# A change to a kernel

A Trainium2 kernel in raw Bass. Each change is traced through the code before it is run; then its result is given, and at the end why.

## The inputs

From the reference program:

~~~python
kernel_name = 'mk_adaln_d1_jaxref_r2_e56152'
_drawn_inputs = setup_inputs
def setup_inputs(seed: int=0):
    np.random.seed(seed)
    _w = jnp.asarray
    def _L0_attn_setup():
        import jax, jax.numpy as jnp
        import numpy as np
        EPS = 1e-12
        key = jax.random.key(seed)
        k1, k2 = jax.random.split(key)
        b, n, d = (4, 2048, 512)
        x = jax.random.normal(k1, (b, n, d), dtype=jnp.float32)
        W_qkva = jax.random.normal(k2, (3 * d, d), dtype=jnp.float32) * 0.02
        gamma = jnp.ones((d,), dtype=jnp.float32)
        return {'x': x, 'W_qkva': W_qkva, 'gamma': gamma}
    _L0_attn_in = _L0_attn_setup()
    def _L0_ffn_setup():
        import jax, jax.numpy as jnp
        import numpy as np
        BLOCK = 16
        _GRID = jnp.array([0.0, 0.5, 1.0, 1.5, 2.0, 3.0, 4.0, 6.0], dtype=jnp.float32)
        _MID = jnp.array([0.25, 0.75, 1.25, 1.75, 2.5, 3.5, 5.0], dtype=jnp.float32)
        def fp4_quant_dequant(x):
            shape = x.shape
            xb = x.reshape(shape[:-1] + (shape[-1] // BLOCK, BLOCK))
            scale = jnp.max(jnp.abs(xb), axis=-1, keepdims=True) / 6.0
            scale = jnp.maximum(scale, jnp.float32(1e-12))
            xn = xb / scale
            idx = jnp.searchsorted(_MID, jnp.abs(xn))
            q = _GRID[idx] * jnp.sign(xn) * scale
            return q.reshape(shape)
        def fp4_linear(x, w):
            xq = fp4_quant_dequant(x)
            wq = fp4_quant_dequant(w)
            return jnp.einsum('bsk,nk->bsn', xq, wq)
        key = jax.random.key(seed)
        k1, k2, k3, k4 = jax.random.split(key, 4)
        H, I = (512, 1408)
        x = jax.random.normal(k1, (4, 2048, H), dtype=jnp.float32)
        w_gate = jax.random.normal(k2, (I, H), dtype=jnp.float32) * 0.02
        w_up = jax.random.normal(k3, (I, H), dtype=jnp.float32) * 0.02
        w_down = jax.random.normal(k4, (H, I), dtype=jnp.float32) * 0.02
        return {'x': x, 'w_gate': w_gate, 'w_up': w_up, 'w_down': w_down}
    _L0_ffn_in = _L0_ffn_setup()
    _L0_c = _w((lambda *s: np.random.randn(*s).astype(np.float32) * 0.05)(2, 512))
    _L0_wmod = _w((lambda *s: np.random.randn(*s).astype(np.float32) * 0.05)(512, 6 * 512) * 512 ** (-0.5))
    _d = {'L0_attn_x': _L0_attn_in['x'], 'L0_attn_W_qkva': _L0_attn_in['W_qkva'], 'L0_attn_gamma': _L0_attn_in['gamma'], 'L0_ffn_w_gate': _L0_ffn_in['w_gate'], 'L0_ffn_w_up': _L0_ffn_in['w_up'], 'L0_ffn_w_down': _L0_ffn_in['w_down'], 'L0_c': _L0_c, 'L0_wmod': _L0_wmod}
    _x0 = _d['L0_attn_x']
    _d['L0_attn_x'] = jax.random.normal(jax.random.fold_in(jax.random.key(seed), 1), (2, 4096, 512), dtype=_x0.dtype)
    del _x0
    return _d
def setup_inputs(seed=0):
    import zlib
    import numpy as np
    out = dict(_drawn_inputs(seed))
    spreads = {'L0_attn_gamma': (1.0, 0.6)}
    factors = {'L0_ffn_w_gate': 2.689}
    for name, (base, spread) in spreads.items():
        noise = np.random.default_rng([zlib.crc32(name.encode()), seed]).standard_normal(out[name].shape)
        drawn = base * np.exp(spread * noise) if base else spread * noise
        out[name] = jnp.asarray(drawn.astype(out[name].dtype))
    for name, factor in factors.items():
        out[name] = (out[name] * factor).astype(out[name].dtype)
    return out
~~~

## The kernel

This version passes the check below. Parts that the changes do not touch are left out, as marked.

~~~python
from contextlib import ExitStack
import concourse.bass as bass
from concourse import mybir
ALU = mybir.AluOpType
ACT = mybir.ActivationFunctionType
AX = mybir.AxisListType
F32 = mybir.dt.float32
F16 = mybir.dt.float16
BF16 = mybir.dt.bfloat16
I32 = mybir.dt.int32
U16 = mybir.dt.uint16
P = 128
LN_EPS = 1e-5
NORM_EPS = 1e-12
SCALE_EPS = 1e-12
BLOCK = 16
EXPONENT = 0x7F800000
U_BITS = 10
X_BITS = 14
H_BITS = 12
MAGIC = 1.5 * 2.0 ** 22
UNDER_ONE = 1.0 - 2.0 ** -22
TO_STEP = 2.0 ** 22
def adaln_block_kernel(nc, x, w_qkva, gamma, w_gate, w_up, w_down, c, w_mod, out):
    B, S, D = x.shape
    F = w_gate.shape[0]
    KD = D // P
    KF = F // P
    GT = 512
    NJ = GT // P
    NG = S // GT
    NT = S // P
    CH = D // P
    NQ = 3 * CH
    CHUNKS = [(s, min(GT, F - s)) for s in range(0, F, GT)]
    NC = len(CHUNKS)
    NBX, NBF = D // BLOCK, F // BLOCK
    ARENA = 24576
    assert D == GT and F % P == 0 and NC == 3 and NG % 2 == 0 and NT % 2 == 0
    x1_dram = nc.dram_tensor("x1_scratch", (B, S, D), F32, kind="Internal").ap()
    mod_dram = nc.dram_tensor("modulation_scratch", (3, B, D), F32, kind="Internal").ap()
# ... lines 42 to 45 left out
    with ExitStack() as ctx:
        def sb(name, shape, dt=F32):
            return ctx.enter_context(nc.sbuf_tensor(name, shape, dt))
        def sem(name):
            return ctx.enter_context(nc.semaphore(name))
# ... lines 51 to 60 left out
        NV = (B + 1) * KD
# ... lines 62 to 72 left out
        arena = sb("arena", [P, ARENA])
        used = [0]
        def view(n):
            used[0] += n
            assert used[0] <= ARENA, used[0]
            return arena[:, used[0] - n:used[0]]
        bank = [ctx.enter_context(nc.psum_tensor(f"bank{n}", [P, 512], F32)) for n in range(8)]
        def wait(eng, s, value):
            if not (isinstance(value, int) and value <= 0):
                eng.wait_ge(s, value)
        def groups(body):
            for b in range(B):
                for g in range(NG):
                    body(b * NG + g, g % 2, b, g == 0, g == NG - 1)
# ... lines 87 to 98 left out
        SLOT = (1, 0, 2, 4, 3, 5)
# ... lines 100 to 171 left out
        NGA = B * NG
        q_bank, t_bank = bank[0:2], bank[6:8]
        kv_banks, a_banks = (bank[2], bank[3], bank[7]), (bank[4], bank[5], bank[6])
        TWO_BANKS = 2 * CH
        def turn_of(n):
            return n % 2 if n < TWO_BANKS else (n - TWO_BANKS) % 3
        def kv_bank(i, m):
            return kv_banks[turn_of(CH * i + m)]
        def a_bank(i, m):
            return a_banks[turn_of(CH * i + m)]
        def bank_free(n):
            return n - 1 if n < TWO_BANKS + 2 else 0 if n == TWO_BANKS + 2 else n - 2
        WARM = 3
        ROWS = ((4, one_cb, 1.0), (3, sbb, 0.0), (5, gb, 0.0))
        NROW = len(ROWS)
        ROW_BANK = (t_bank[0], t_bank[1], t_bank[0])
        WQ_TILES = [(part, k) for part in (2, 1, 0) for k in range(KD)]
        WQ_BANKS = [bank[n] for n in (5, 6, 7, 4, 1, 0, 6, 7, 1, 0, 6, 7)]
        WQ_AFTER = (0, 0, 0, 0, 0, 0, 2, 3, 5, 6, 7, 8)
        MIX_ROWS = ((1, 0, one_ca, 1.0, bank[0]), (0, 0, sa, 0.0, bank[1]), (1, 1, one_ca, 1.0, bank[3]),
                    (0, 1, sa, 0.0, bank[2]))
        NWQ = len(WQ_TILES)
        def gamma_scale(part):
            return col("gamma_a", KD) if part == 2 else gamma_col
        def wmod_part(part):
            return wmod[:, SLOT.index(part)]
        def mod_row(part):
            return wmod_part(part)[0:B, 0, :]
        def keep_row(eng, n, kept):
            eng.dma_start(mod_dram[n], mod_row(ROWS[n][0])).then_inc(kept, 16)
        def spread_row(eng, n, loaded):
            eng.dma_start(ROWS[n][1][:, :, :], mod_dram[n].unsqueeze(0).broadcast_to([P, B, D])).then_inc(loaded, 16)
        ga_row = mod_row(2)
        def wait_uT(eng, i):
            if i == 0:
                eng.wait_ge(u0_loaded, 16 * NJ)
            elif i > 0:
                eng.wait_ge(uT_loaded[i % 2], 16 * NJ * ((i + 1) // 2))
        W_TURNS = 4
        NW = KF + CH
        assert NW == NGA - 1
        W_AT = {0: ((1, 1), (1, 2), (1, 2), (1, 3), (1, 3)), 1: ((2, 0), (2, 1), (2, 1), (2, 2), (2, 2)),
                2: ((3, -1), (3, 0), (3, 0), (3, 1), (3, 1)), NW - 1: ((NW, -1), (NW, -1), (NW, 0), (NW, 1), (NW, 1))}
        NORMALISE, STEP, ROUND, HIGH, LOW = range(5)
        def weight_at(w, step):
            return W_AT.get(w, ((w, 3), (w + 1, 0), (w + 1, 0), (w + 1, 1), (w + 1, 1)))[step]
        def weights_near(i):
            return range(max(0, i - 1), min(NW, i + 1))
        def kind_of(w):
            return "gate, up" if w < KF else "down"
# ... lines 222 to 227 left out
        def w_width(w):
            return 2 * D if kind_of(w) == "gate, up" else F
# ... lines 230 to 250 left out
        BN, MEAN, VAR, RSTD, MR, SMAX, TWO_P, PH, DSC, HK = (slice(0, 6), slice(6, 7), slice(7, 8), slice(8, 9),
                                                         slice(9, 10), slice(10, 11), slice(11, 12), slice(12, 13),
                                                         slice(13, 14), slice(14, 15))
        NTA = B * NT
        LAST = NTA - 1
        H_PARTS = ((0, 2 * GT), (2 * GT, F))
# ... lines 257 to 262 left out
        last_loaded, last_x2_ready = [[sem(f"last_{h}_loaded{n}") for h in ("hi", "lo")] for n in range(2)], sem("last_x2_ready")
        f_bn_ready, f_mv_ready, f_var_ready = sem("f_bn_ready"), sem("f_mv_ready"), sem("f_var_ready")
        f_rstd_ready, f_mr_ready, f_shift_ready = sem("f_rstd_ready"), sem("f_mr_ready"), sem("f_shift_ready")
        f_xhat_ready, f_cb_ready, f_adaln_ready = sem("f_xhat_ready"), sem("f_cb_ready"), sem("f_adaln_ready")
# ... lines 267 to 278 left out
        with nc.Block() as block:
            @block.sync
            def _(sp):
# ... lines 282 to 287 left out
                def load_modulation(part):
                    sp.dma_start(wmod_part(part), w_mod_part[part]).then_inc(wmod_loaded[part], 16)
                def load_maximum(raw, src, w):
                    sp.dma_start(raw.rearrange("p (n k) -> p n k", k=src.shape[1]),
                                 src.rearrange("(n p) k -> p n k", p=P)).then_inc(raw_loaded[w], 16)
                def load_halves(part):
                    for ks, loaded in ((slice(0, KD // 2), first_half_loaded[part]), (slice(KD // 2, KD), wmod_loaded[part])):
                        sp.dma_start(wmod_part(part)[:, ks], w_mod_part[part][:, ks]).then_inc(loaded, 16)
# ... lines 296 to 326 left out
                def load_residual_group(i):
                    wait(sp, x1_stored, 16 * i)
                    sp.dma_start(xr, x_group[i]).then_inc(xr_loaded, 16)
# ... lines 330 to 336 left out
                def load_normalised(i, p):
                    sp.wait_ge(f_xhat_ready, i - 1)
                    sp.dma_start(xn_in[p], x1_tile[i]).then_inc(x_in_loaded[p], 16)
# ... lines 340 to 362 left out
                def load_group(i):
                    if i < NGA:
                        sp.wait_ge(ssq_ready, NJ * (i - 1))
                        sp.dma_start(xs[i % 2], x_group[i]).then_inc(xs_loaded[i % 2], 16)
# ... lines 367 to 373 left out
                def group(i, p, b, first, last):
# ... lines 375 to 382 left out
                    if i > 1:
                        load_residual_group(i - 1)
                    if i < NGA - 1:
                        turn_u(i + 1, 1 - p)
                        if i == NGA - 2:
                            sp.wait_ge(ssq_ready, NJ * NGA)
                            for t in range(2):
                                sp.dma_start(xn_in[t], x1_tile[t]).then_inc(x_in_loaded[t], 16)
# ... lines 391 to 417 left out
                def load_residual(i, p):
                    wait(sp, x2_ready, i - 1)
                    sp.dma_start(x_res[p], x1_tile[i]).then_inc(x_res_loaded[p], 16)
                def store(i, p):
                    sp.wait_ge(x2_ready, i + 1)
                    sp.dma_start(out_tile[i], gated[p]).then_inc(out_stored[p], 16)
# ... lines 424 to 435 left out
                groups(group)
                turn_mix(NGA - 1)
                load_residual_group(NGA - 1)
                load_normalised(4, 0)
                turn_x(2, 0)
# ... lines 441 to 445 left out
                load_residual(1, 1)
                sp.wait_ge(x1_ready, NJ * NGA)
                sp.dma_start(x1_group[NGA - 1], xr).then_inc(x1_stored, 16)
                for t in range(1, 3):
                    slot(t, t % 2)
                sp.wait_ge(x1_stored, 16 * NGA)
                with sp.Fori(3, NTA - 7, 2) as i:
                    slot(i, 1)
# ... lines 454 to 466 left out
            def _(pool):
# ... lines 468 to 489 left out
                    pool.wait_ge(ssq_ready, NJ * (i + 1))
                    pool.tensor_tensor(spare[:, 0:1], spare[:, 1:2], spare[:, 2:3], ALU.mult)
                    pool.tensor_scalar(rnorm[:, p, :], ssq[:, p, :], NORM_EPS ** 2, None, ALU.max).then_inc(ssq_kept, 1)
                    pool.wait_ge(ssq_kept, i + 1)
                    pool.tensor_tensor(rnorm[:, p, :], rnorm[:, p, :], minus_half[:, 0:NJ], ALU.pow).then_inc(pow_ready, 1)
                    pool.wait_ge(pow_ready, i + 1)
                    pool.tensor_tensor(spare[:, 0:1], spare[:, 1:2], spare[:, 2:3], ALU.mult)
                    pool.tensor_scalar(rnorm[:, p, :], rnorm[:, p, :], float(D) ** 0.5 * 2.0 ** U_BITS, None,
                                       ALU.mult).then_inc(rnorm_ready, 1)
                shifts(0, 0)
                adaln(0, 0, 0)
                shifts(1, 1)
                def w_scales(w):
                    pool.wait_ge(w_r_ready, w + 1)
                    if kind_of(w) == "gate, up":
                        s = w_s[:, 0:2 * NBX].rearrange("p (w n) -> p w n", w=2)
                        k = col("w_minus_k", 3)[:, 0:2].unsqueeze(2).broadcast_to([P, 2, NBX])
                    else:
                        s, k = w_s, col("w_minus_k", 3)[:, 2:3].broadcast_to([P, NBF])
                    pool.tensor_tensor(s, s, k, ALU.mult).then_inc(w_sn_ready, 1)
                def w_dequantise(w):
                    n = w_width(w)
                    pool.wait_ge(w_n_ready, w + 1)
                    pool.wait_ge(w_sn_ready, w + 1)
                    t = w_raw[:, 0:n].rearrange("p (b k) -> p b k", k=BLOCK)
                    pool.tensor_tensor(t, t, w_s[:, 0:n // BLOCK].unsqueeze(2).broadcast_to([P, n // BLOCK, BLOCK]),
                                       ALU.mult).then_inc(w_dq_ready, 1)
                def add_x(i, js):
                    for j in js:
                        if j == 0:
                            pool.wait_ge(xr_loaded, 16 * (i + 1))
                        pool.wait_ge(mix_joined, NJ * i + j + 1)
                        pool.tensor_tensor(xr[:, j, :], mix_rows[j % 2], xr[:, j, :], ALU.add).then_inc(x1_ready, 1)
                def group(i, p, b, first, last):
                    if i < NGA - 1:
                        adaln(i + 1, 1 - p, b + last)
                    if i + 2 < NGA:
                        shifts(i + 2, p)
                    if i == 1:
                        add_x(0, range(NJ))
                        pool.wait_ge(wk_ready, 1)
                    for w in weights_near(i):
                        if weight_at(w, ROUND)[0] == i and w < NW - 1:
                            w_scales(w)
                            w_dequantise(w)
                    if 1 < i < NGA - 1:
                        add_x(i - 1, range(NJ))
                groups(group)
                def ffn_shifts(i, p):
                    st = fst[:, p, :]
                    pool.wait_ge(f_mv_ready, i + 1)
                    pool.tensor_tensor(st[:, RSTD], st[:, VAR], ln_eps[:, 0:1], ALU.add).then_inc(f_var_ready, 1)
                    pool.wait_ge(f_var_ready, i + 1)
                    pool.tensor_tensor(st[:, RSTD], st[:, RSTD], minus_half[:, 0:1], ALU.pow).then_inc(f_rstd_ready, 1)
                    pool.wait_ge(f_rstd_ready, i + 1)
                    pool.tensor_tensor(st[:, MR], st[:, MEAN], st[:, RSTD], ALU.mult).then_inc(f_mr_ready, 1)
                    pool.wait_ge(f_mr_ready, i + 1)
                    pool.tensor_tensor(st[:, MR], st[:, MR], minus_one[:, 0:1], ALU.mult).then_inc(f_shift_ready, 1)
                def ffn_adaln(i, p, b):
                    pool.wait_ge(f_xhat_ready, i + 1)
                    pool.tensor_tensor(xn[p], xn[p], one_cb[:, b, :], ALU.mult).then_inc(f_cb_ready, 1)
                    pool.wait_ge(f_cb_ready, i + 1)
                    pool.tensor_tensor(xn[p], xn[p], sbb[:, b, :], ALU.add).then_inc(f_adaln_ready, 1)
                def xq(i, p, b):
                    pool.wait_ge(xq_scale_ready, i + 1)
                    pool.tensor_tensor(sn_x[p], s_x[p], col("x_minus_k", B)[:, b:b + 1].broadcast_to([P, NBX]),
                                       ALU.mult).then_inc(xq_minus_scale_ready, 1)
                    pool.wait_ge(xq_minus_scale_ready, i + 1)
                    pool.wait_ge(xq_grid_ready, i + 1)
                    pool.tensor_tensor(xn[p].rearrange("p (b k) -> p b k", k=BLOCK),
                                       xn[p].rearrange("p (b k) -> p b k", k=BLOCK),
                                       sn_x[p].unsqueeze(2).broadcast_to([P, NBX, BLOCK]), ALU.mult).then_inc(xq_ready, 1)
                def h_scales(i, p):
                    pool.wait_ge(hq_two_over_p_ready, i + 1)
                    wait(pool, hq_ready, i - 1)
                    pool.tensor_tensor(fst[:, p, HK], fst[:, p, TWO_P], h_minus[:, 0:1], ALU.mult).then_inc(hq_factor_ready, 1)
                    pool.wait_ge(hq_factor_ready, i + 1)
                    pool.tensor_tensor(sn_h[p], s_h[p], fst[:, p, HK].broadcast_to([P, NBF]),
                                       ALU.mult).then_inc(hq_minus_scale_ready, 1)
                    pool.wait_ge(hq_p_ready, i + 1)
                    wait(pool, gated_ready, i - 1)
                    pool.tensor_tensor(fst[:, p, DSC], fst[:, p, PH], col("down_scale"), ALU.mult).then_inc(down_scale_ready, 1)
                def ffn_add_x(i, p):
                    pool.wait_ge(gated_ready, i + 1)
                    wait(pool, x_res_loaded[p], 8 * (i - p) + 16)
                    pool.tensor_tensor(gated[p], gated[p], x_res[p], ALU.add).then_inc(x2_ready, 1)
                pool.wait_ge(ffn_rows_loaded, 16 * NROW)
                for i in range(2):
                    ffn_shifts(i, i)
                    ffn_adaln(i, i, 0)
                xq(0, 0, 0)
                w_scales(NW - 1)
                w_dequantise(NW - 1)
                add_x(NGA - 2, (0, 1))
                xq(1, 1, 0)
                add_x(NGA - 2, (2, 3))
                for i in range(2, 4):
                    ffn_shifts(i, i - 2)
                    ffn_adaln(i, i - 2, 0)
                xq(2, 0, 0)
                add_x(NGA - 1, (0, 1))
                def tile(i, p, b, first, last, b3, b4):
                    if b == 0 and first:
                        h_scales(0, 0)
                        ffn_shifts(4, 0)
                        ffn_adaln(4, 0, 0)
                        xq(3, 1, 0)
                        add_x(NGA - 1, (2, 3))
                        return
                    if b4 is not None:
                        ffn_shifts(i + 4, p)
                    h_scales(i, p)
                    if b3 is not None:
                        xq(i + 3, 1 - p, b3)
                    if b4 is not None:
                        ffn_adaln(i + 4, p, b4)
                    if not (isinstance(i, int) and (i < 1 or i >= LAST - 1)):
                        ffn_add_x(i - 1, 1 - p)
                tiles(pool, tile)
                ffn_add_x(LAST - 2, 1)
                ffn_add_x(LAST - 1, 0)
            @block.scalar
            def _(act):
                act.wait_ge(vec_turned, 1)
                act.activation(silu_c[:, :, :].rearrange("p k b -> p b k"),
                               bank[3][:, 0:B * KD].rearrange("p (b k) -> p b k", b=B), ACT.Silu).then_inc(silu_ready, 1)
                def copy_mix_row(n):
                    _, b, row, add, space = MIX_ROWS[n]
                    act.wait_ge(mix_row_ready, n + 1)
                    if add:
                        act.activation(row[:, b, :], space[:, :], ACT.Identity, bias=spare[:, 3:4]).then_inc(mix_row_copied, 1)
                    else:
                        act.activation(row[:, b, :], space[:, :], ACT.Copy).then_inc(mix_row_copied, 1)
                def copy_ga_row():
                    act.wait_ge(ga_row_ready, 1)
                    act.activation(ga_row, bank[3][0:B, :], ACT.Copy).then_inc(ga_row_copied, 1)
                def apply(i, p, js=range(NJ)):
                    act.wait_ge(shift_ready, i + 1)
                    wait(act, xs_loaded[p], 8 * (i - p) + 16)
                    wait(act, u_lo_ready, NJ * i)
                    for j in js:
                        act.activation(u[:, j, :], xs[p][:, j, :], ACT.Identity, scale=rstd[:, p, j:j + 1],
                                       bias=shift[:, p, j:j + 1]).then_inc(xhat_ready, 1)
                def squares(i, p, js=range(NJ)):
                    for j in js:
                        if i == 0:
                            act.wait_ge(h0_ready, j + 1)
                        else:
                            act.wait_ge(h_ready, NJ * (i - 1) + j + 1)
                        act.activation(xs[p][:, j, :], u[:, j, :], ACT.Square,
                                       accum_out=ssq[:, p, j:j + 1]).then_inc(ssq_ready, 1)
                def u_hi(i, p):
                    act.wait_ge(rnorm_ready, i + 1)
                    wait_uT(act, i - 1)
                    for j in range(NJ):
                        act.activation(u_half[:, 0, j, :], u[:, j, :], ACT.Copy,
                                       scale=rnorm[:, p, j:j + 1]).then_inc(u_hi_ready, 1)
                def decays(i, m):
                    act.wait_ge(a_ready, CH * i + m + 1)
                    wait(act, mix_split, CH * i + m - 1)
                    act.activation(decay[m % 2], a_bank(i, m)[:, :], ACT.Sigmoid,
                                   scale=col("a_scale")).then_inc(decay_ready, 1)
                def split_mix(i, m):
                    act.wait_ge(mix_ready, CH * i + m + 1)
                    wait(act, mixT_loaded, 16 * i)
                    act.activation(mix_bits[:, :, :, m, :],
                                   decay[m % 2].bitcast(U16).rearrange("p (j t h) -> p h j t", j=NJ, h=2),
                                   ACT.Copy).then_inc(mix_split, 1)
                def join_mix(i, js):
                    act.wait_ge(mixT_loaded, 16 * (i + 1))
                    for j in js:
                        wait(act, x1_ready, NJ * i + j - 1)
                        act.activation(mix_rows[j % 2].bitcast(U16).rearrange("p (c h) -> p c h", h=2),
                                       mixT_bits[:, :, j, :].rearrange("p h c -> p c h"),
                                       ACT.Copy).then_inc(mix_joined, 1)
                def w_steps(w):
                    act.wait_ge(w_y_ready, w + 1)
                    wait(act, wT_loaded, 16 * W_TURNS * w)
                    n = w_width(w)
                    act.activation(w_step[:, 0:n], w_raw[:, 0:n], ACT.Abs, scale=TO_STEP).then_inc(w_step_ready, 1)
                def w_hi(w):
                    act.wait_ge(w_dq_ready, w + 1)
                    n = w_width(w)
                    act.activation(w_half[:, 0, 0:n], w_raw[:, 0:n], ACT.Copy).then_inc(w_hi_ready, 1)
                apply(0, 0, (0,))
                copy_mix_row(0)
                apply(0, 0, (1, 2, 3))
                copy_mix_row(1)
                squares(0, 0)
                copy_mix_row(2)
                u_hi(0, 0)
                def wq_high(n):
                    part, k = WQ_TILES[n]
                    act.wait_ge(wq_turned, n + 1)
                    act.activation(wq_hi[:, k, part * D:(part + 1) * D], WQ_BANKS[n][:, :], ACT.Copy,
                                   scale=gamma_scale(part)[:, k:k + 1]).then_inc(wq_hi_ready, 1)
                act.wait_ge(gamma_scaled, 1)
                for n in range(KD):
                    wq_high(n)
                copy_mix_row(3)
                copy_ga_row()
                decays(0, 0)
                act.wait_ge(gamma_scaled, 2)
                for n in range(KD, NWQ):
                    wq_high(n)
                    if n == KD + 1:
                        decays(0, 1)
                def ffn_apply(i, p):
                    act.wait_ge(f_shift_ready, i + 1)
                    wait(act, x_in_loaded[p], 8 * (i - p) + 16)
                    wait(act, x_lo_ready, i - 1)
                    act.activation(xn[p], xn_in[p], ACT.Identity, scale=fst[:, p, RSTD],
                                   bias=fst[:, p, MR]).then_inc(f_xhat_ready, 1)
                def steps_of_x(i, p):
                    act.wait_ge(xq_y_ready, i + 1)
                    wait(act, xq_grid_ready, i)
                    act.activation(step_x, xn[p], ACT.Abs, scale=TO_STEP).then_inc(xq_step_ready, 1)
                def x_hi(i, p):
                    act.wait_ge(xq_ready, i + 1)
                    wait(act, xT_loaded[p], 8 * (i - p))
                    act.activation(x_half[p][:, 0, :], xn[p], ACT.Copy).then_inc(x_hi_ready, 1)
                def silu(i, p, b, n):
                    at, w = CHUNKS[n]
                    act.wait_ge(gate_ready, NC * i + n + 1)
                    if n == 0:
                        wait(act, h_lo_ready, i - 1)
                    act.activation(h[p][:, at:at + w], g_bank[n][:, 0:w], ACT.Silu,
                                   scale=col("gate_scale", B)[:, b:b + 1]).then_inc(silu_gate_ready, 1)
                def h_hi(i, p, n=0, cut=slice(0, F)):
                    act.wait_ge(hq_ready, i + 1 + n)
                    wait(act, hT_hi_loaded[p], 8 * (i - p))
                    act.activation(h_half[p][:, 0, cut], h[p][:, cut], ACT.Copy).then_inc(h_hi_ready, 1)
                def steps_of_h(i, p, n=0, cut=slice(0, F)):
                    act.wait_ge(hq_y_ready, i + 1 + n)
                    wait(act, hq_grid_ready, i)
                    act.activation(step_h[:, cut], h[p][:, cut], ACT.Abs, scale=TO_STEP).then_inc(hq_step_ready, 1)
                def group(i, p, b, first, last):
                    more = i < NGA - 1
                    def weights(at):
                        for w in weights_near(i):
                            if weight_at(w, STEP) == (i, at):
                                w_steps(w)
                            if weight_at(w, HIGH) == (i, at):
                                w_hi(w)
                    if i == 0:
                        apply(1, 1)
                        squares(1, 1)
                        split_mix(0, 0)
                        decays(0, 2)
                        split_mix(0, 1)
                        u_hi(1, 1)
                        decays(0, 3)
                        apply(2, 0)
                        split_mix(0, 2)
                        return
                    split_mix(i - 1, 3)
                    decays(i, 0)
                    if more:
                        weights(-1)
                    else:
                        ffn_apply(0, 0)
                        ffn_apply(1, 1)
                        weights(-1)
                        decays(i, 1)
                        steps_of_x(0, 0)
                        split_mix(i, 0)
                        join_mix(i - 1, (0, 1))
                        x_hi(0, 0)
                        decays(i, 2)
                        weights(1)
                        steps_of_x(1, 1)
                        split_mix(i, 1)
                        join_mix(i - 1, (2, 3))
                        x_hi(1, 1)
                        decays(i, 3)
                        split_mix(i, 2)
                        ffn_apply(2, 0)
                        ffn_apply(3, 1)
                        return
                    squares(i + 1, 1 - p)
                    weights(0)
                    u_hi(i + 1, 1 - p)
                    decays(i, 1)
                    split_mix(i, 0)
                    join_mix(i - 1, (0, 1))
                    weights(1)
                    decays(i, 2)
                    if i + 2 < NGA:
                        apply(i + 2, p)
                    join_mix(i - 1, (2, 3))
                    split_mix(i, 1)
                    weights(2)
                    decays(i, 3)
                    split_mix(i, 2)
                    weights(3)
                groups(group)
                split_mix(NGA - 1, 3)
                steps_of_x(2, 0)
                silu(0, 0, 0, 0)
                x_hi(2, 0)
                silu(0, 0, 0, 1)
                def tile(i, p, b, first, last, b3, b4):
                    if b == 0 and first:
                        silu(0, 0, 0, 2)
                        join_mix(NGA - 1, (0, 1))
                        steps_of_h(0, 0)
                        steps_of_x(3, 1)
                        silu(1, 1, 0, 0)
                        ffn_apply(4, 0)
                        join_mix(NGA - 1, (2, 3))
                        h_hi(0, 0)
                        x_hi(3, 1)
                        return
                    if b == B - 1 and last:
                        for n in range(2):
                            silu(i, p, b, n + 1)
                        for n, (c0, c1) in enumerate(H_PARTS):
                            steps_of_h(i, p, n, slice(c0, c1))
                            h_hi(i, p, n, slice(c0, c1))
                        return
                    silu(i, p, b, 1)
                    silu(i, p, b, 2)
                    if b3 is not None:
                        steps_of_x(i + 3, 1 - p)
                    steps_of_h(i, p)
                    if not (b == B - 1 and last):
                        silu(i + 1, 1 - p, b + last, 0)
                    if b4 is not None:
                        ffn_apply(i + 4, p)
                    if b3 is not None:
                        x_hi(i + 3, 1 - p)
                    h_hi(i, p)
                tiles(act, tile)
            @block.tensor
            def _(pe):
                pe.wait_ge(ident_ready, 1)
                pe.wait_ge(c_loaded, 32)
                pe.transpose(bank[3][:, 0:NV], vec_rows[:, :], ident[0:NV, 0:NV]).then_inc(vec_turned, 1)
                def mix_row(n):
                    part, b, _, _, space = MIX_ROWS[n]
                    pe.wait_ge(first_half_loaded[part], 16)
                    for k in range(KD):
                        if k == KD // 2:
                            pe.wait_ge(wmod_loaded[part], 16)
                        last = pe.matmul(space[:, :], silu_wide[:, b, k, :], wmod_part(part)[:, k, :],
                                         start=(k == 0), stop=(k == KD - 1))
                    last.then_inc(mix_row_ready, 1)
                def ffn_row(n):
                    pe.wait_ge(wmod_loaded[ROWS[n][0]], 16)
                    wait(pe, mod_copied, n - 1)
                    for k in range(KD):
                        last = pe.matmul(ROW_BANK[n][0:B, :], silu_c[:, k, :], wmod_part(ROWS[n][0])[:, k, :],
                                         start=(k == 0), stop=(k == KD - 1))
                    last.then_inc(mod_ready, 1)
                def turn_wq(n):
                    part, k = WQ_TILES[n]
                    pe.wait_ge(wq_loaded[part], 16)
                    wait(pe, wq_split, WQ_AFTER[n])
                    for m in range(CH):
                        last = pe.transpose(WQ_BANKS[n][:, m * P:(m + 1) * P], wq_nat[part][:, m, k * P:(k + 1) * P],
                                            ident[:, :])
                    last.then_inc(wq_turned, 1)
                def turn_maximum(space, part, ready, turned, n=4, done=4):
                    pe.wait_ge(ready, done)
                    pe.transpose(space[0:n, 0:P], part, ident[:, :]).then_inc(turned, 1)
                def spread_maximum(space, ready, all_ready, n=4, time=1):
                    pe.wait_ge(ready, time)
                    pe.matmul(space[:, P:P + n], ones[0:n, :], col("top_diagonal", 4)[0:n, 0:n],
                              start=True, stop=True).then_inc(all_ready, 1)
                pe.wait_ge(silu_wide_ready, 1)
                pe.wait_ge(gamma_copied, 1)
                for _ in range(WARM):
                    pe.matmul(bank[0][:, :], ident[:, :], silu_wide[:, 0].rearrange("p k m -> p (k m)"), start=True, stop=True)
                mix_row(0)
                mix_row(1)
                for n in range(KD):
                    turn_wq(n)
                mix_row(2)
                pe.wait_ge(mix_row_copied, 2)
                turn_maximum(bank[0], col("part_max", 4)[:, 2:4], max_ready, max_turned, 2, 2)
                turn_wq(KD)
                spread_maximum(bank[0], max_diagonal, max_all, 2)
                mix_row(3)
                pe.wait_ge(mix_row_copied, 3)
                pe.wait_ge(wmod_loaded[2], 16)
                for k in range(KD):
                    last = pe.matmul(bank[3][0:B, :], silu_c[:, k, :], wmod_part(2)[:, k, :],
                                     start=(k == 0), stop=(k == KD - 1))
                last.then_inc(ga_row_ready, 1)
                def turn_ga():
                    pe.wait_ge(ga_row_copied, 1)
                    for m in range(CH):
                        last = pe.transpose(bank[3][:, 2 * P + m * B:2 * P + (m + 1) * B], ga_row[:, m * P:(m + 1) * P],
                                            ident[0:B, 0:B])
                    last.then_inc(ga_turned, 1)
                def product(i, p, m, part, dst, ready):
                    at = slice(part * D + m * P, part * D + (m + 1) * P)
                    n = 0
                    for k in range(KD):
                        for w, half in ((wq_hi, 0), (wq_hi, 1), (wq_lo, 0)):
                            last = pe.matmul(dst[:, :].rearrange("p (j t) -> p j t", j=NJ), w[:, k, at],
                                             uT[p][:, half, :, k, :],
                                             start=(n == 0), stop=(n == 3 * KD - 1))
                            n += 1
                    last.then_inc(ready, 1)
                def product_a(i, p, m):
                    if m == 0:
                        wait_uT(pe, i)
# ... lines 898 to 901 left out
                def product_kv(i, p, m):
                    wait(pe, state_ready, bank_free(CH * i + m))
                    product(i, p, m, 1, kv_bank(i, m), kv_ready)
                def product_q(i, p, m):
                    wait(pe, mix_ready, CH * i + m - 1)
                    product(i, p, m, 0, q_bank[m % 2], q_ready)
# ... lines 908 to 996 left out
                pe.wait_ge(wT_loaded, 16 * W_TURNS * KF)
                pe.wait_ge(mix_ready, CH * NGA - 1)
                def tile(i, p, b, first, last, b3, b4):
                    gate_up(i, p, 0)
                    if isinstance(i, int) and i == 0:
                        pe.wait_ge(mix_ready, CH * NGA)
                    if not (isinstance(i, int) and (i < 2 or i == LAST)):
                        down(i - 2, p)
                    gate_up(i, p, 1)
                    gate_up(i, p, 2)
# ... lines 1007 to 1011 left out
            def _(dve):
                step = [0]
                def then(ins):
                    step[0] += 1
                    ins.then_inc(setup_step, 1)
                    dve.wait_ge(setup_step, step[0])
# ... lines 1018 to 1027 left out
                def mean_var(i, p):
                    for j in range(NJ):
                        dve.bn_aggr(mv[:, p, j, :], bn[:, p, j, :]).then_inc(mv_ready, 1)
# ... lines 1031 to 1060 left out
                def part_maximum(n, part):
                    dve.wait_ge(wq_loaded[part], 16)
                    dve.tensor_reduce(col("part_max", 4)[:, n:n + 1], wq_nat[part], AX.XY, ALU.max,
                                      apply_absolute_value=True).then_inc(max_ready, 1)
# ... lines 1065 to 1070 left out
                def product_scale(dst):
                    then(dve.tensor_scalar(col("p").bitcast(I32), col("bound").bitcast(I32), EXPONENT, None,
                                           ALU.bitwise_and))
                    then(dve.tensor_scalar(dst, col("p"), 2.0 ** -(X_BITS + U_BITS), None, ALU.mult))
# ... lines 1075 to 1122 left out
                def weight_max(w, raw):
                    dve.wait_ge(raw_loaded[min(w, 2)], 16 if w < 2 else 32)
                    dve.tensor_reduce(col("part_max", 4)[:, w:w + 1], raw, AX.X, ALU.max,
                                      apply_absolute_value=True).then_inc(wmax_ready, 1)
# ... lines 1127 to 1169 left out
                def w_blocks(n):
                    return w_raw[:, 0:n].rearrange("p (b k) -> p b k", k=BLOCK)
# ... lines 1172 to 1195 left out
                def w_lo(w):
                    dve.wait_ge(w_hi_ready, w + 1)
                    n = w_width(w)
                    dve.tensor_tensor(w_half[:, 1, 0:n], w_raw[:, 0:n], w_half[:, 0, 0:n], ALU.subtract).then_inc(w_lo_ready, 1)
                def ffn_stats(i, p):
                    st = fst[:, p, :]
                    wait(dve, x_in_loaded[p], 8 * (i - p) + 16)
                    wait(dve, f_xhat_ready, i - 1)
                    dve.bn_stats(st[:, BN], xn_in[p]).then_inc(f_bn_ready, 1)
                def ffn_mean_var(i, p):
                    dve.bn_aggr(fst[:, p, 6:8], fst[:, p, BN]).then_inc(f_mv_ready, 1)
                def blocks(t):
                    return t.rearrange("p (b k) -> p b k", k=BLOCK)
# ... lines 1209 to 1213 left out
                def x_scale(i, p):
                    dve.wait_ge(xq_amax_ready, i + 1)
                    dve.tensor_scalar(s_x[p], s_x[p], 1.0 / 6.0, SCALE_EPS, ALU.mult, ALU.max).then_inc(xq_scale_ready, 1)
                def x_recip(i, p):
                    dve.wait_ge(xq_scale_ready, i + 1)
                    dve.reciprocal(r_x, s_x[p]).then_inc(xq_recip_ready, 1)
# ... lines 1220 to 1224 left out
                def x_magic(i, p):
                    dve.wait_ge(xq_step_ready, i + 1)
                    dve.scalar_tensor_tensor(t_x, step_x, MAGIC, xn[p], ALU.max, ALU.add).then_inc(xq_sum_ready, 1)
                def x_round(i, p):
                    dve.wait_ge(xq_sum_ready, i + 1)
                    dve.scalar_tensor_tensor(xn[p], step_x, MAGIC, t_x, ALU.max, ALU.subtract).then_inc(xq_grid_ready, 1)
                def normalise_x(i, p):
                    for step in (x_max, x_scale, x_recip, x_y):
                        step(i, p)
                def round_x(i, p):
                    for step in (x_magic, x_round):
                        step(i, p)
                def quantise_x(i, p):
                    normalise_x(i, p)
                    round_x(i, p)
                def x_lo(i, p):
                    dve.wait_ge(x_hi_ready, i + 1)
                    dve.tensor_tensor(x_half[p][:, 1, :], xn[p], x_half[p][:, 0, :], ALU.subtract).then_inc(x_lo_ready, 1)
                def hidden(i, p, b, n):
                    at, w = CHUNKS[n]
                    dve.wait_ge(silu_gate_ready, NC * i + n + 1)
                    dve.wait_ge(up_ready, NC * i + n + 1)
                    dve.scalar_tensor_tensor(h[p][:, at:at + w], up_bank[n][:, 0:w], col("up_scale", B)[:, b:b + 1],
                                             h[p][:, at:at + w], ALU.mult, ALU.mult).then_inc(hidden_ready, 1)
                WHOLE = slice(0, F)
                def h_blocks(cut):
                    return slice(cut.start // BLOCK, cut.stop // BLOCK)
                def h_max(i, p, n=0, cut=WHOLE):
                    dve.wait_ge(hidden_ready, NC * (i + 1) if cut.stop == F else NC * i + cut.stop // GT)
                    wait(dve, hq_minus_scale_ready, i - 1)
                    dve.tensor_reduce(s_h[p][:, h_blocks(cut)], blocks(h[p][:, cut]), AX.X, ALU.max,
                                      apply_absolute_value=True).then_inc(hq_amax_ready, 1)
                def h_scale(i, p, n=0, cut=WHOLE):
                    nb = h_blocks(cut)
                    dve.wait_ge(hq_amax_ready, i + 1 + n)
                    dve.tensor_scalar(s_h[p][:, nb], s_h[p][:, nb], 1.0 / 6.0, SCALE_EPS, ALU.mult,
                                      ALU.max).then_inc(hq_scale_ready, 1)
                def h_largest(i, p, n=0):
                    dve.wait_ge(hq_scale_ready, i + 1 + n)
                    wait(dve, down_scale_ready, i - 1)
                    dve.tensor_reduce(fst[:, p, SMAX], s_h[p], AX.X, ALU.max).then_inc(hq_largest_ready, 1)
                def h_recip(i, p, n=0, cut=WHOLE):
                    nb = h_blocks(cut)
                    dve.wait_ge(hq_scale_ready, i + 1 + n)
                    dve.reciprocal(r_h[:, nb], s_h[p][:, nb]).then_inc(hq_recip_ready, 1)
                def h_power(i, p):
                    st = fst[:, p, :]
                    dve.wait_ge(hq_largest_ready, i + 1)
                    dve.tensor_scalar(st[:, TWO_P].bitcast(I32), st[:, SMAX].bitcast(I32), EXPONENT, EXPONENT,
                                      ALU.bitwise_and, ALU.bitwise_xor).then_inc(hq_two_over_p_ready, 1)
                    dve.tensor_scalar(st[:, PH].bitcast(I32), st[:, SMAX].bitcast(I32), EXPONENT, None,
                                      ALU.bitwise_and).then_inc(hq_p_ready, 1)
                def h_y(i, p, n=0, cut=WHOLE):
                    nb = h_blocks(cut)
                    dve.wait_ge(hq_recip_ready, i + 1 + n)
                    dve.scalar_tensor_tensor(blocks(h[p][:, cut]), blocks(h[p][:, cut]), UNDER_ONE,
                                             r_h[:, nb].unsqueeze(2).broadcast_to([P, nb.stop - nb.start, BLOCK]),
                                             ALU.mult, ALU.mult).then_inc(hq_y_ready, 1)
                def h_magic(i, p, n=0, cut=WHOLE):
                    dve.wait_ge(hq_step_ready, i + 1 + n)
                    dve.scalar_tensor_tensor(t_h[:, cut], step_h[:, cut], MAGIC, h[p][:, cut], ALU.max,
                                             ALU.add).then_inc(hq_sum_ready, 1)
                def h_round(i, p, n=0, cut=WHOLE):
                    dve.wait_ge(hq_sum_ready, i + 1 + n)
                    dve.scalar_tensor_tensor(h[p][:, cut], step_h[:, cut], MAGIC, t_h[:, cut], ALU.max,
                                             ALU.subtract).then_inc(hq_grid_ready, 1)
                def h_quantised(i, p, n=0, cut=WHOLE):
                    nb = h_blocks(cut)
                    dve.wait_ge(hq_grid_ready, i + 1 + n)
                    dve.wait_ge(hq_minus_scale_ready, i + 1)
                    dve.tensor_tensor(blocks(h[p][:, cut]), blocks(h[p][:, cut]),
                                      sn_h[p][:, nb].unsqueeze(2).broadcast_to([P, nb.stop - nb.start, BLOCK]),
                                      ALU.mult).then_inc(hq_ready, 1)
# ... lines 1298 to 1308 left out
                def first_stats(i):
                    ffn_stats(i, i % 2)
                    dve.wait_ge(f_bn_ready, i + 1)
                    ffn_mean_var(i, i % 2)
                def stats_mean_var(i, p):
                    stats(i, p)
                    dve.wait_ge(bn_ready, NJ * (i + 1))
                    mean_var(i, p)
                def group(i, p, b, first, last):
                    more, two_more = i + 1 < NGA, i + 2 < NGA
                    def weights(at):
                        for w in weights_near(i):
                            for step, name in ((w_normalise, NORMALISE), (w_round, ROUND), (w_lo, LOW)):
                                if weight_at(w, name) == (i, at):
                                    step(w)
                    if i == 0:
                        mix(0, 0, 0, 0, True)
                        weight_max(0, raw_gate)
                        mix(0, 0, 0, 1, True)
                        copy_row(0)
                        copy_row(1)
                        u_lo(1, 1)
                        stats_mean_var(2, 0)
                        copy_row(2)
                        weight_max(1, raw_up)
                        mix(0, 0, 0, 2, True)
                        mix(0, 0, 0, 3, True)
                        return
                    if i == 1:
                        dve.wait_ge(ffn_rows_kept, 16 * NROW)
                    if two_more:
                        stats_mean_var(i + 2, p)
                    weights(-1)
                    mix(i, p, b, 0, first)
                    if not more:
                        normalise_x(0, 0)
                        weights(0)
                        round_x(0, 0)
                        mix(i, p, b, 1, first)
                        x_lo(0, 0)
                        normalise_x(1, 1)
                        weights(1)
                        round_x(1, 1)
                        mix(i, p, b, 2, first)
                        x_lo(1, 1)
                        first_stats(2)
                        first_stats(3)
                        mix(i, p, b, 3, first)
                        return
                    weights(0)
                    if i == 1:
                        weight_max(2, raw_down[0])
                        weight_max(3, raw_down[1])
                    u_lo(i + 1, 1 - p)
                    mix(i, p, b, 1, first)
                    if i == 1:
                        diagonal(t_bank[0], wmax_turned, wmax_diagonal)
                    weights(1)
                    if i == 1:
                        weight_scales()
                    mix(i, p, b, 2, first)
                    weights(2)
                    mix(i, p, b, 3, first)
                    if i == 5:
                        finish_modulation()
                    if i == NGA - 2:
                        first_stats(0)
                        first_stats(1)
                    weights(3)
                groups(group)
                dve.wait_ge(wT_loaded, 16 * W_TURNS * (NGA - 1))
                def last_tile():
                    first, rest = [slice(c0, c1) for c0, c1 in H_PARTS]
                    hidden(LAST, 1, B - 1, 1)
                    h_max(LAST, 1, 0, first)
                    h_scale(LAST, 1, 0, first)
                    h_recip(LAST, 1, 0, first)
                    h_y(LAST, 1, 0, first)
                    hidden(LAST, 1, B - 1, 2)
                    h_max(LAST, 1, 1, rest)
                    h_scale(LAST, 1, 1, rest)
                    h_largest(LAST, 1, 1)
                    h_power(LAST, 1)
                    h_magic(LAST, 1, 0, first)
                    h_round(LAST, 1, 0, first)
                    h_quantised(LAST, 1, 0, first)
                    h_recip(LAST, 1, 1, rest)
                    h_y(LAST, 1, 1, rest)
                    gate_out(LAST - 2, 1, B - 1)
                    h_lo(LAST, 1, 0, first)
                    h_magic(LAST, 1, 1, rest)
                    h_round(LAST, 1, 1, rest)
                    h_quantised(LAST, 1, 1, rest)
                    h_lo(LAST, 1, 1, rest)
                quantise_x(2, 0)
                hidden(0, 0, 0, 0)
                x_lo(2, 0)
                hidden(0, 0, 0, 1)
                def tile(i, p, b, first, last, b3, b4):
                    if b == 0 and first:
                        hidden(0, 0, 0, 2)
                        h_max(0, 0)
                        ffn_stats(4, 0)
                        h_scale(0, 0)
                        h_recip(0, 0)
                        h_largest(0, 0)
                        h_power(0, 0)
                        ffn_mean_var(4, 0)
                        h_y(0, 0)
                        normalise_x(3, 1)
                        h_magic(0, 0)
                        hidden(1, 1, 0, 0)
                        h_round(0, 0)
                        h_quantised(0, 0)
                        round_x(3, 1)
                        h_lo(0, 0)
                        x_lo(3, 1)
                        return
                    if b == B - 1 and last:
                        last_tile()
                        return
                    hidden(i, p, b, 1)
                    hidden(i, p, b, 2)
                    def x_step(step):
                        if b3 is not None:
                            step(i + 3, 1 - p)
                    h_max(i, p)
                    if b4 is not None:
                        ffn_stats(i + 4, p)
                    x_step(x_max)
                    h_scale(i, p)
                    x_step(x_scale)
                    if b4 is not None:
                        ffn_mean_var(i + 4, p)
                    h_recip(i, p)
                    x_step(x_recip)
                    h_largest(i, p)
                    x_step(x_y)
                    h_power(i, p)
                    h_y(i, p)
                    x_step(x_magic)
                    x_step(x_round)
                    h_magic(i, p)
                    if not (b == B - 1 and last):
                        hidden(i + 1, 1 - p, b + last, 0)
                    h_round(i, p)
                    h_quantised(i, p)
                    x_step(x_lo)
                    if not (b == 0 and first or isinstance(i, int) and i == LAST - 1):
                        gate_out(i - 1, 1 - p, b - first)
                    h_lo(i, p)
                tiles(dve, tile)
                gate_out(LAST - 1, 0, B - 1)
                gate_out(LAST, 1, B - 1)
                dve.wait_ge(x_res_loaded[1], 8 * (LAST - 1) + 16)
                dve.wait_ge(gated_ready, LAST + 1)
                dve.tensor_tensor(gated[1], gated[1], x_res[1], ALU.add).then_inc(last_x2_ready, 1)
_INS = ['L0_attn_x', 'L0_attn_W_qkva', 'L0_attn_gamma', 'L0_ffn_w_gate', 'L0_ffn_w_up', 'L0_ffn_w_down', 'L0_c',
        'L0_wmod']
_OUTS = [((2, 4096, 512), 'float32')]
def kernel(**inputs):
    import numpy as _np
    import concourse.bacc as _bacc
    from concourse import mybir as _mybir
    from concourse.bass_utils import run_bass_kernel_spmd as _run
    nc = _bacc.Bacc("TRN2", target_bir_lowering=False, num_devices=1)
    arrays, args = {}, []
    for name in _INS:
        a = _np.ascontiguousarray(inputs[name])
        arrays[f"in_{name}_dram"] = a
        args.append(nc.dram_tensor(f"in_{name}_dram", a.shape, _mybir.dt.from_np(a.dtype), kind="ExternalInput").ap())
    for i, (shape, dtype) in enumerate(_OUTS):
        dt = _mybir.dt.from_np(_np.dtype(dtype))
        args.append(nc.dram_tensor(f"out_{i}_dram", shape, dt, kind="ExternalOutput").ap())
    adaln_block_kernel(nc, *args)
    r = _run(nc, [arrays], core_ids=[0])
    got = tuple(r.results[0][f"out_{i}_dram"] for i in range(len(_OUTS)))
    return got[0]
~~~

## The check

Each version is built for the chip and then run in the instruction-level simulator with its race detector on. The run must end, and the outputs must be finite and agree with the reference within bounds. A version can fail by a data race, a semaphore race, a deadlock, NaN or inf, wrong values, a read of memory that it has not written, or a refusal by the build. The simulator fills memory that was never written with NaN and refuses most reads of bytes that still belong to an earlier tile. The race detector takes semaphore waits and drains, with what follows from them, as order. Queue order serves between TensorE's matmuls and transposes, except in the row-tile case below; on another engine it does not order a compute instruction's write after an earlier compute instruction's read, whatever the distance. It also counts as data races, when nothing orders them, two engines on one PSUM bank and 32-partition quadrant, reads included; two matmuls from different row tiles of one tiling mode into one bank and quadrant; and two Pool instructions in which different Q7 cores both read or both write the same 16 partitions, the cores being counted from each operand's start partition. A wait on an engine's compute instruction covers its earlier compute instructions. Most reads of SBUF or PSUM bytes last written under another tensor's name are refused, padding included.

## Change 1, to the kernel above

~~~diff
--- before.py
+++ after.py
@@ -587,10 +587,10 @@
                     ffn_shifts(i, i - 2)
                     ffn_adaln(i, i - 2, 0)
                 xq(2, 0, 0)
-                add_x(NGA - 1, (0, 1))
                 def tile(i, p, b, first, last, b3, b4):
                     if b == 0 and first:
                         h_scales(0, 0)
+                        add_x(NGA - 1, (0, 1))
                         ffn_shifts(4, 0)
                         ffn_adaln(4, 0, 0)
                         xq(3, 1, 0)
@@ -793,8 +793,8 @@
                         silu(0, 0, 0, 2)
                         join_mix(NGA - 1, (0, 1))
                         steps_of_h(0, 0)
+                        silu(1, 1, 0, 0)
                         steps_of_x(3, 1)
-                        silu(1, 1, 0, 0)
                         ffn_apply(4, 0)
                         join_mix(NGA - 1, (2, 3))
                         h_hi(0, 0)
@@ -1408,16 +1408,16 @@
                     if b == 0 and first:
                         hidden(0, 0, 0, 2)
                         h_max(0, 0)
-                        ffn_stats(4, 0)
                         h_scale(0, 0)
                         h_recip(0, 0)
                         h_largest(0, 0)
                         h_power(0, 0)
-                        ffn_mean_var(4, 0)
                         h_y(0, 0)
                         normalise_x(3, 1)
                         h_magic(0, 0)
+                        ffn_stats(4, 0)
                         hidden(1, 1, 0, 0)
+                        ffn_mean_var(4, 0)
                         h_round(0, 0)
                         h_quantised(0, 0)
                         round_x(3, 1)
~~~

### Trace

1. Hunks, in order.
- Pool: `add_x(NGA - 1, (0, 1))` moves from before the tile loop to after `h_scales(0, 0)` in the first tile. It touches `xr`, `mix_rows`, `mix_joined`, `x1_ready`.
- ACT, first tile: `silu(1, 1, 0, 0)` moves ahead of `steps_of_x(3, 1)`. It touches `h[1]`, `g_bank[0]`, `silu_gate_ready`, and `step_x`, `xn[1]`, `xq_step_ready`.
- DVE, first tile: `ffn_stats(4, 0)` moves from after `h_max(0, 0)` to after `h_magic(0, 0)`, and `ffn_mean_var(4, 0)` from after `h_power(0, 0)` to after `hidden(1, 1, 0, 0)`. They touch `fst[:, 0, BN]`, `fst[:, 0, 6:8]`, `f_bn_ready`, `f_mv_ready`.

2. Pool hunk: can `h_scales(0, 0)` now block the add? B=2 and S=4096 give NG=8, NGA=16, NJ=4. `h_scales` waits for `hq_two_over_p_ready` 1 and `hq_p_ready` 1, both from DVE `h_power(0, 0)`. DVE reaches it through `hidden(0, 0, 0, 2)`, `h_max`, `h_scale`, `h_recip`, `h_largest`. These need `silu_gate_ready` 3, which comes from `silu(0, 0, 0, 2)`, the first ACT item of the tile. Its waits with `i - 1` are skipped at i=0.

3. ACT `join_mix(15, (0, 1))` waits for `x1_ready` 59 and 60. `add_x(NGA - 2, ...)` finishes at 4*15 = 60, before the moved call. `join_mix(15, (2, 3))` needs 61 and 62, supplied by the moved add, which needs `mix_joined` 61 and 62 from the earlier join. No cycle: 60, join, add, 62, join.

4. ACT hunk: does `silu(1, 1, 0, 0)` need anything from `steps_of_x(3, 1)`? It waits for `gate_ready` 3*1+0+1 = 4; the `h_lo_ready` wait is value 0 and skipped. It writes `h[1][:, 0:512]`, whereas `steps_of_x` reads `xn[1]` and writes `step_x`. The buffers are disjoint. `gate_up` is partly left out, but tile 1's gate product has no printed dependence on quantising tile 3.

5. `steps_of_x(3, 1)` then waits for `xq_y_ready` 4, from `normalise_x(3, 1)`, which DVE issues before `h_magic(0, 0)`. `h_magic` needs `hq_step_ready` 1 from `steps_of_h(0, 0)`, ahead of both moved ACT items. `hidden(1, 1, 0, 0)` needs `silu_gate_ready` 4, now earlier. No circular wait here.

6. DVE hunk, write side. `ffn_stats(4, 0)` waits for `x_in_loaded[0]` 8*4+16 = 48 and `f_xhat_ready` 3, so tile 2's use of `xn_in[0]` and of the mean and `RSTD` preceding its normalise has ended. The old BN read by tile 2's `bn_aggr` is covered by `first_stats(3)`, whose `f_bn_ready` 4 wait follows that read. The overwrite is safe.

7. DVE hunk, read side. `ffn_mean_var` is `dve.bn_aggr(fst[:, p, 6:8], fst[:, p, BN])` with no wait of its own. What ordered it before? In the old order `h_scale(0, 0)` was issued after `ffn_stats`, and `h_recip` waited for `hq_scale_ready` 1. A wait on a DVE compute instruction covers earlier DVE compute ones, so `bn_stats` was complete.

8. What orders it now? The sequence is `h_magic`, `bn_stats`, `hidden(1, 1, 0, 0)`, `bn_aggr`. The only waits between are `silu_gate_ready` 4 (ACT) and `up_ready` 4 (PE). The ACT silu follows `steps_of_h(0, 0)`, which waited for `hq_y_ready` 1, issued before `bn_stats`. The printed PE waits carry nothing about `f_bn_ready` for tile 4. The next wait, `hq_sum_ready` 1 in `h_round`, comes after `bn_aggr` and names `h_magic`, issued before `bn_stats`.

9. Could the intervening `hidden` suffice? The Trainium skill's VectorE page says the drain does not make a same-engine read-after-write safe, though it reports that an intervening DVE op removed the measured staleness. The check, however, counts waits and drains as order and gives queue order only to TensorE. So the six BN columns are written and read with nothing ordering them.

10. Other trips. The middle tile (i=3, say) issues `ffn_stats(i + 4)`, `x_max`, `h_scale`, then `x_scale`, which waits for `xq_amax_ready`. Since `x_max` follows `bn_stats`, that wait covers it. `first_stats` waits explicitly on `f_bn_ready`. The gap exists only in the first tile, once, for tile 4.

11. Forecast: the Pool and ACT moves form no cycle. The moved `bn_aggr` lost the `hq_scale_ready` wait that covered `bn_stats`, on every schedule. A data race on `fst[:, 0, BN]` is expected first; the remaining doubt is whether the detector accepts one intervening instruction.

Verdict before the run: it fails with a data race (chance of passing: 16 in 100).

### Result

The version failed with a data race.

~~~text
RaceCondition: Single-core race (core 0)
READ(arena) without proper synchronization with prior op WRITE(arena) which is DVE instruction #614, but this READ is only synchronized with DVE instructions through #611.
Prior Instruction I-9986 : DVE BNStats wait:S[f_xhat_ready]>=3 out=[dt.float32@arena_set+17568:[[24576, 128], [1, 6]]] in=[dt.float32@arena_set+12288:[[24576, 128], [1, 512]]]  update:S[f_bn_ready]++1
Current Instruction I-9990 : DVE BNStatsAggregate out=[dt.float32@arena_set+17574:[[24576, 128], [1, 2]]] in=[dt.float32@arena_set+17568:[[24576, 128], [1, 6]]]  update:S[f_mv_ready]++1
  F
~~~

## Trying a fix

Steps 7 and 8 found this: WRITE #614 is tile 4's `bn_stats` into columns 17568 to 17573, and the READ by `bn_aggr` is ordered only through #611. A repair can supply `f_bn_ready` 5 directly before `ffn_mean_var(4, 0)`, keeping the moved order.

~~~diff
--- before.py
+++ after.py
@@ -1418,4 +1418,5 @@
                         ffn_stats(4, 0)
                         hidden(1, 1, 0, 0)
+                        dve.wait_ge(f_bn_ready, 5)
                         ffn_mean_var(4, 0)
                         h_round(0, 0)
~~~

Tiles 0 to 4 each raise `f_bn_ready` once, so 5 names the moved `bn_stats`. That instruction is already queued ahead of the wait, so no new cycle arises, and the next increment, for tile 5, is issued after the wait. The middle tiles and `first_stats` already have their order. The remaining risk is a second fault in the Pool or ACT move, resting on left-out lines; it looks small. Chance of passing: 92 in 100.

The patched version passed the check.

The run confirms that the added wait closes the race and that the three moves together build and pass; no run tested the Pool or ACT hunk alone, and the patched version was not run on a chip. The patch cures the fault and keeps the whole change. It gives up only an overlap of `bn_aggr` with an unfinished `bn_stats`. The wait could also stand before `hidden(1, 1, 0, 0)`. The forecast's word on middle tiles leans on `x_max` and `tiles`, both left out.

## Why change 1 failed

The deciding rule is the check's own: on DVE, only waits and drains, with what follows from them, order a read after a write. Before the change `h_recip` waited for `hq_scale_ready` 1 and `h_power` for `hq_largest_ready` 1. Both waits preceded `bn_aggr` and counted instructions issued after `bn_stats`.

Harm on a chip is not settled: by the Trainium skill's VectorE page, such a pair without a semaphore is unsafe, yet one intervening DVE op, as `hidden` is here, removed the measured staleness.

The trace in hindsight. Step 8 decided it, with step 7 naming a lost wait that had covered `bn_stats`; `h_power`'s wait, which step 7 does not name, covered it as well.

Step 8 rested partly on `gate_up`, which is left out. The first result settles that no PE wait carried the order. It also settles the doubt of steps 9 and 11: one intervening DVE instruction does not count as order for the detector.

Step 10 rested on the left-out `x_max` and `tiles`. The passing of the patched version supports it. That version also keeps the Pool and ACT moves, which supports steps 2 to 5, and it supports step 6 on the moved write.

To carry over. When a DVE producer or its consumer is moved to a new place in the queue, look between them for a drain, or for a wait that covers the producer: a wait on it, on a later DVE compute instruction, or on another engine's instruction that was itself ordered after the producer's completion. The consumer may have borrowed its order from an unrelated step's wait, as `bn_aggr` did here from `h_recip` and `h_power`.
